# A change to a kernel

A Trainium2 kernel in raw Bass. Each change is traced through the code before it is run; then its result is given, and at the end why.

## The inputs

From the reference program:

~~~python
kernel_name = 'mk_adaln_d2_jaxref_r8_f7acf5'
~~~

The reference program's inputs, by name, type and shape:

~~~text
L0_attn_x: float32 [2, 1024, 256]
L0_attn_Wq: float32 [256, 256]
L0_attn_bq: float32 [256]
L0_attn_Wk: float32 [256, 256]
L0_attn_bk: float32 [256]
L0_attn_Wv: float32 [256, 256]
L0_attn_bv: float32 [256]
L0_ffn_gate_w: float32 [64, 256]
L0_ffn_gu_w: float32 [64, 128, 256]
L0_ffn_dp_w: float32 [64, 256, 64]
L0_ffn_sh_gate_w: float32 [64, 256]
L0_ffn_sh_up_w: float32 [64, 256]
L0_ffn_sh_down_w: float32 [256, 64]
L0_ffn_sh_gate1_w: float32 [1, 256]
L0_c: float32 [2, 256]
L0_wmod: float32 [256, 1536]
L1_attn_W_query: float32 [256, 256]
L1_attn_W_key: float32 [256, 256]
L1_attn_W_value: float32 [256, 256]
L1_attn_W_out: float32 [256, 256]
L1_attn_b_out: float32 [256]
L1_ffn_W_q: float32 [256, 128]
L1_ffn_keys: float32 [2, 64, 64]
L1_ffn_down_embed: float32 [512, 256]
L1_ffn_up_embed: float32 [512, 256]
L1_ffn_gate_w: float32 [256, 1024]
L1_ffn_up_w: float32 [256, 1024]
L1_ffn_down_w: float32 [1024, 256]
L1_c: float32 [2, 256]
L1_wmod: float32 [256, 1536]
~~~

## The kernel

This version passes the check below. Parts that the changes do not touch are left out, as marked.

~~~python
from contextlib import ExitStack
import concourse.bass as bass
from concourse import mybir
F32 = mybir.dt.float32
F32R = mybir.dt.float32r
BF16 = mybir.dt.bfloat16
U32 = mybir.dt.uint32
ALU = mybir.AluOpType
ACT = mybir.ActivationFunctionType
AX = mybir.AxisListType
P = 128
BATCH, SEQ, D = 2, 1024, 256
T = BATCH * SEQ
NT = T // P
TB = SEQ // P
KC = D // P
GW = 512
NG = T // GW
GB = SEQ // GW
# ... lines 20 to 22 left out
HEADS, HD = 16, 16
# ... lines 24 to 28 left out
HQ = 4
MASKED = -1.0e30
REPLACED = -3.0e38
# ... lines 32 to 35 left out
    shape = list(v.shape)
    shape[axis] = n
# ... lines 38 to 44 left out
def build(nc, a):
# ... lines 46 to 54 left out
    def sb(stack, name, shape, dt=F32):
        return stack.enter_context(nc.sbuf_tensor(name, shape, dt))
    with ctx:
        wt_dram = nc.dram_tensor("router_weights_t", (2 * PAIRS0, T), F32, kind="Internal").ap()
        qk_dram = nc.dram_tensor("qk_parts", (2, 3, BATCH * D, SEQ), BF16, kind="Internal").ap()
        ps = ctx.enter_context(nc.psum_tensor("ps", [P, 8, GW], F32))
# ... lines 61 to 77 left out
        ident_b = cbf[:, 0:P]
        mask_s = cbf[:, P:2 * P]
# ... lines 80 to 88 left out
        def ln_stats(g, link):
# ... lines 90 to 95 left out
            nc.vector.tensor_scalar(veps[:, 4 * g:4 * g + 4], mv[:, 4 * g:4 * g + 4, 1], EPS, None,
                                    ALU.add).then_inc(s_var, 1)
# ... lines 98 to 103 left out
        def ln_transposes(g, bank):
            for c in range(KC):
                for j in range(4):
                    last = nc.tensor.transpose(ps[:, bank + c, j * P:(j + 1) * P],
                                               xn[:, 4 * g + j, c * P:(c + 1) * P], ident)
            return last
        def ln_modulate(layer, shift, scale, g, bank):
            for c in range(KC):
                last = nc.scalar.activation(h_t[:, c, g * GW:(g + 1) * GW], ps[:, bank + c, :], ACT.Identity,
# ... lines 113 to 115 left out
        def high_h(layer, shift, scale, g, bank):
            for c in range(KC):
                last = nc.scalar.activation(h_hi[:, c, g * GW:(g + 1) * GW], ps[:, bank + c, :], ACT.Identity,
# ... lines 119 to 138 left out
        def guard(g, tmp, link):
# ... lines 140 to 142 left out
            link(nc.vector.scalar_tensor_tensor(g, tmp[0], -1.0, tmp[1], ALU.add, ALU.mult))
        def mod_finish(layer, link, src, parts):
            for part in parts:
# ... lines 146 to 148 left out
                last = nc.vector.tensor_scalar(m[:, 2:4, :], m[:, 2:4, :], 1.0, None, ALU.add)
            return last
        kept = len(held)
        with ExitStack() as st:
# ... lines 153 to 164 left out
            probs = sb(st, "probs", [P, 3, SEQ])
            probs_t = sb(st, "probs_t", [P, 2, SEQ])
# ... lines 167 to 180 left out
            with nc.Block() as block:
# ... lines 182 to 225 left out
                def _(dve):
# ... lines 227 to 243 left out
                    for g in range(NG):
# ... lines 245 to 249 left out
                        for m in range(KC):
                            dve.wait_ge(s_proj, 6 * g + 2 + m + 1)
                            nc.vector.tensor_scalar(kt[:, m, g * GW:(g + 1) * GW], ps[:, 4 + m, :],
                                                    bqk[:, 1, m:m + 1], None, ALU.add).then_inc(s_pev_d, 1)
# ... lines 254 to 325 left out
            s_sc, s_mx, s_exp, s_pt, s_ptd, s_pta, s_av, s_out = [sem(n) for n in
# ... lines 327 to 329 left out
            with nc.Block() as block:
# ... lines 331 to 334 left out
                def _(pe):
                    def scores(t):
# ... lines 337 to 340 left out
                        for lo in range(0, n, GW):
                            w = min(GW, n - lo)
                            out = ps[:, 2 * (t % 2) + lo // GW, 0:w]
                            diag = lo + w == n
                            for k in range(KC):
                                last = nc.tensor.matmul(out, qt[:, k, t * P:(t + 1) * P],
                                                        kt[:, k, b * SEQ + lo:b * SEQ + lo + w],
                                                        start=k == 0, stop=k == KC - 1 and not diag)
                            if diag:
                                last = nc.tensor.matmul(out[:, w - P:w], ident_b, mask_s, start=False, stop=True)
# ... lines 351 to 388 left out
                def _(act):
                    for t in range(NT + 1):
                        if t < NT:
                            n = (t % TB + 1) * P
                            act.wait_ge(s_mx, t + 1)
                            if t >= 3:
                                act.wait_ge(s_pt, pt_count(t - 2) - 1)
                            nc.scalar.activation(probs[:, t % 3, 0:n],
                                                 ps[:, 2 * (t % 2):2 * (t % 2) + 2, :].rearrange("p a n -> p (a n)")[:, 0:n],
                                                 ACT.Exp, bias=nmx[:, t:t + 1], scale=D ** -0.5,
                                                 accum_out=zs[:, t:t + 1]).then_inc(s_exp, 1)
# ... lines 400 to 407 left out
                def _(dve):
                    link = chain("b_dve", dve)
                    def output(u):
                        dve.wait_ge(s_av, u + 1)
                        link(nc.vector.scalar_tensor_tensor(att[:, u % 2, :], ps[:, 6 + u % 2, 0:D],
                                                            rz[:, u:u + 1], bv[:, :], ALU.mult, ALU.add))
                        link(nc.vector.tensor_tensor(att2[:, u % 2, :], att[:, u % 2, :], ga[:, u // TB, :], ALU.mult))
                        nc.vector.tensor_tensor(x_tok[:, u, :], x_tok[:, u, :], att2[:, u % 2, :],
                                                ALU.add).then_inc(s_out, 1)
                    for t in range(NT + 1):
                        if t < NT:
                            n = (t % TB + 1) * P
                            dve.wait_ge(s_sc, t + 1)
                            link(nc.vector.reduce_max(
                                mx[:, t:t + 1],
                                ps[:, 2 * (t % 2):2 * (t % 2) + 2, :].rearrange("p a n -> p (a n)")[:, 0:n], AX.X))
                            nc.vector.tensor_scalar(nmx[:, t:t + 1], mx[:, t:t + 1], -(D ** -0.5), None,
                                                    ALU.mult).then_inc(s_mx, 1)
# ... lines 426 to 441 left out
        rzb0 = sb(ctx, "rzb0", [P, KC, SEQ])
# ... lines 443 to 445 left out
        with ExitStack() as st:
# ... lines 447 to 459 left out
            with nc.Block() as block:
# ... lines 461 to 503 left out
                def _(dve):
                    link = chain("c_dve", dve)
                    def choose(g):
# ... lines 507 to 513 left out
                        for t in range(4 * g, 4 * g + 4):
                            last = nc.vector.match_replace(lrep[:, t, :], top[:, t, :], lg[:, t, 0:E0], REPLACED)
                        link(last)
                        link(nc.vector.tensor_tensor(sel[:, ts, :], lrep[:, ts, :], lg[:, ts, 0:E0], ALU.not_equal))
                    def weigh(g):
                        ts = slice(4 * g, 4 * g + 4)
                        dve.wait_ge(s_exd, g + 1)
                        nc.vector.tensor_scalar(esg[:, ts], esg[:, ts], 1.0, None, ALU.add)
                        link(nc.vector.tensor_tensor(ex[:, ts, :], ex[:, ts, :], sel[:, ts, :], ALU.mult))
                        link(nc.vector.tensor_reduce(zsum[:, ts], ex[:, ts, :], AX.X, ALU.add))
# ... lines 524 to 585 left out
        def ffn(tag, layer, pairs, w_ap, weighted, raw_in, side=None):
            with ExitStack() as st:
# ... lines 588 to 592 left out
                wbc = sb(st, f"{tag}_wbc", [P, 3, SEQ]) if weighted else None
# ... lines 594 to 598 left out
                out_t = sb(st, f"{tag}_out", [P, KC, SEQ])
                wb_in = [S(f"wb{i}") for i in range(3)]
                s_whi, s_wlo, s_gu, s_silu, s_t, s_int, s_ihi, s_ilo, s_dn, s_acc, s_tr, s_add = [S(n) for n in
                    ("whi", "wlo", "gu", "silu", "t", "int", "ihi", "ilo", "dn", "acc", "tr", "add")]
# ... lines 603 to 613 left out
                with nc.Block() as block:
                    @block.sync
                    def _(sp):
                        def load(b, q, slot):
# ... lines 618 to 625 left out
                            if weighted:
# ... lines 627 to 633 left out
                                for e in range(2):
                                    row = wt_dram[bass.ds(rows_at[e], 1), b * SEQ:(b + 1) * SEQ]
                                    sp.dma_start(wbc[e * (P // 2):(e + 1) * (P // 2), slot, :],
                                                 row.to_broadcast([P // 2, SEQ])).then_inc(wb_in[slot], 16)
# ... lines 638 to 646 left out
                    def _(pe):
                        def gate_up(b, u, s):
                            slot, g = s // 2, s % 2
                            cols = slice(b * SEQ + g * GW, b * SEQ + (g + 1) * GW)
# ... lines 651 to 765 left out
                    def _(dve):
# ... lines 767 to 778 left out
                        def add_back(b):
                            for t in range(TB):
                                dve.wait_ge(s_tr, b * TB + t + 1)
                                nc.vector.tensor_tensor(x_tok[:, b * TB + t, :], ps[:, 4 + t % 4, 0:D],
                                                        x_tok[:, b * TB + t, :], ALU.add).then_inc(s_add, 1)
# ... lines 784 to 842 left out
        KR = 6 * HD
        KM = KR + 3
# ... lines 845 to 854 left out
        with ExitStack() as vst:
            vs = sb(vst, "v_ones", [P, NU, TB, 2 * HD])
            qk = sb(vst, "qk", [P, 2, 2 * HQ, SEQ], BF16)
            qk_t = h_t[:, :, :].bitcast(BF16).rearrange("p k (s h n) -> p (k s) h n", s=1, h=HQ)
            qs = [qk[:, 0, 0:HQ, :], qk[:, 0, HQ:, :], qk_t[:, 0]]
            ks = [qk[:, 1, 0:HQ, :], qk[:, 1, HQ:, :], qk_t[:, 1]]
            mparts = sb(vst, "mparts", [P, 3 * HQ * TB], BF16)
            mrow = sb(vst, "mrow", [3 * HQ * TB, P], BF16)
            parts = sb(vst, "parts", [P, 4, 3, GW], BF16)
            part1, part2, part3 = [parts[:, :, n, :] for n in range(3)]
            qk_in = [sem(f"f_qk{i}") for i in range(3)]
            s_sts = [sem(f"e_st{i}") for i in range(4)]
            def load_qk(sp, v):
                slot = v % 3
                rows = qk_dram.rearrange("w n (u d) t -> w n d u t", d=HD)
                for r, n in ((0, 3), (3, 2), (5, 1)):
                    for i in range(n):
                        at = slice((r + i) * HD, (r + i + 1) * HD)
                        sp.dma_start(qs[slot][at, :, :],
                                     rows[0, i, :, v * HQ:(v + 1) * HQ, :]).then_inc(qk_in[slot], 16)
                        sp.dma_start(ks[slot][at, :, :],
                                     rows[1, 3 - n, :, v * HQ:(v + 1) * HQ, :]).then_inc(qk_in[slot], 16)
            with ExitStack() as st:
# ... lines 878 to 885 left out
                with nc.Block() as block:
                    @block.sync
                    def _(sp):
                        for j in range(NJ):
                            g, w, m = j // 4, (j // 2) % 2, j % 2
                            b, col = g // GB, (g % GB) * GW
                            if j == 8:
                                for i in range(4):
                                    sp.wait_ge(s_sts[i], 16 * 2)
# ... lines 895 to 898 left out
                            sp.dma_start(qk_dram[w, :, b * D + m * P:b * D + (m + 1) * P, col:col + GW]
                                         .rearrange("n p c -> p n c"), parts[:, j % 4]).then_inc(s_sts[j % 4], 16)
                    @block.scalar
                    def _(act):
# ... lines 903 to 910 left out
                        for g in range(NG):
                            if g + 1 < NG:
                                modulate(g + 1)
                            for j in range(4 * g, 4 * g + 4):
                                act.wait_ge(s_proj, 6 * g + j % 4 + 1)
                                if j >= 4:
                                    act.wait_ge(s_sts[j % 4], 16 * (j // 4))
# ... lines 918 to 925 left out
                    def _(dve):
# ... lines 927 to 932 left out
                        nc.vector.memset(qk[KR:KM, 1, :, :], 1.0)
# ... lines 934 to 938 left out
                                dve.wait_ge(s_p1, j + 1)
                                if j >= 4:
                                    dve.wait_ge(s_p3, j - 3)
                                nc.vector.tensor_tensor(rest[:, j % 4, :], ps[:, 2 + j % 4, :], part1[:, j % 4, :],
                                                        ALU.subtract).then_inc(s_rest, 1)
                    @block.gpsimd
                    def _(pool):
                        ln_pool(pool, 2, range(2))
                        low_h(pool, 0, s_h).then_inc(s_hlo, 1)
                        for g in range(NG):
                            if g + 2 < NG:
                                ln_pool(pool, 2, (g + 2,))
                            if g + 1 < NG:
                                low_h(pool, g + 1, s_h).then_inc(s_hlo, 1)
                            for j in range(4 * g, 4 * g + 4):
                                pool.wait_ge(s_p2, j + 1)
                                nc.gpsimd.tensor_tensor(part3[:, j % 4, :], rest[:, j % 4, :], part2[:, j % 4, :],
                                                        ALU.subtract).then_inc(s_p3, 1)
                    @block.tensor
                    def _(pe):
                        pe.wait_ge(s_ln, 1)
                        ln_transposes(0, 0).then_inc(s_lnt, 1)
                        for g in range(NG):
                            pe.wait_ge(s_h, g + 1)
                            for w in range(2):
                                for m in range(KC):
                                    if g:
                                        pe.wait_ge(s_p1, 4 * (g - 1) + 2 * w + m + 1)
                                        pe.wait_ge(s_rest, 4 * (g - 1) + 2 * w + m + 1)
                                    for n, wt in enumerate((wq_hi, wq_lo)):
                                        for k in range(KC):
                                            nc.tensor.matmul(ps[:, 2 + 2 * w + m, :], wt[:, w, k, m * P:(m + 1) * P],
                                                             h_hi[:, k, g * GW:(g + 1) * GW],
                                                             start=n == 0 and k == 0, stop=False)
                            if g + 1 < NG:
                                pe.wait_ge(s_ln, g + 2)
                                ln_transposes(g + 1, 0).then_inc(s_lnt, 1)
                            pe.wait_ge(s_hlo, g + 1)
                            for w in range(2):
                                for m in range(KC):
                                    for k in range(KC):
                                        last = nc.tensor.matmul(ps[:, 2 + 2 * w + m, :], wq_hi[:, w, k, m * P:(m + 1) * P],
                                                                h_lo[:, k, g * GW:(g + 1) * GW],
                                                                start=False, stop=k == KC - 1)
                                    last.then_inc(s_proj, 1)
                            for m in range(2):
                                if g:
                                    pe.wait_ge(s_v, 4 * (g - 1) + 2 * m + 2)
                                for i in range(2):
                                    t = 4 * g + 2 * m + i
                                    for n, (h, wt) in enumerate(((h_hi, wq_hi), (h_hi, wq_lo), (h_lo, wq_hi))):
                                        for k in range(KC):
                                            last = nc.tensor.matmul(ps[:, 6 + m, i * D:(i + 1) * D],
                                                                    h[:, k, t * P:(t + 1) * P], wt[:, 2, k, :],
                                                                    start=n == 0 and k == 0, stop=n == 2 and k == KC - 1)
                                last.then_inc(s_proj, 1)
            with ExitStack() as st:
                tiles = [(0, j) for j in range(4)] + [(1, j) for j in range(8)]
                NTI = len(tiles)
                STEPS = NTI * HQ
                LAG = 2
                EARLY, LATE_ROWS = 10, 3
                entries = []
                for v in range(NV + 1):
                    for n in range(HQ * TB):
                        if v < NV:
                            entries.append((v, n))
                        if v and n == LATE_ROWS:
                            entries.append((v - 1, HQ * TB))
                place = {e: n for n, e in enumerate(entries)}
                ahead = place[0, HQ * TB] + 1 + EARLY
                due = [min(len(entries), ahead + (s + 1) * (HQ * TB + 1) // STEPS) for s in range(NV * STEPS)]
                p_pre = xn[:, :, :].rearrange("p (r a) d -> p r (a d)", a=2)
                p_post = rzb0[:, :, :].rearrange("p k (r n) -> p (k r) n", n=GW)
                diagonal = [n for n, (g, j) in enumerate(tiles) if j >= 4 * g]
                def p_tiles(at):
                    n = (at % 3) * HQ
                    return p_pre[:, n:n + HQ, :] if n < 8 else p_post
                def p_tile(at, h):
                    n = (at % 3) * HQ + h
# ... lines 1019 to 1024 stand in the diff
                s_cst = [sem("f_cst0"), sem("f_cst1")]
                def width(n):
                    g, j = tiles[n]
                    return (4 * g + 4 - max(4 * g, j)) * P
                with nc.Block() as block:
                    @block.sync
                    def _(sp):
                        def rows(v):
                            slot = v % 3
                            sp.wait_ge(s_mx, place[v, HQ * TB] + 1)
                            sp.dma_start(qs[slot][KR:KM, :, :].rearrange("p h (i q) -> p (h i) q", q=P),
                                         mrow[:, :]).then_inc(s_rows, 16)
                        def store(v):
                            b = v // (NV // BATCH)
                            sp.wait_ge(s_cx, 2 * (v + 1))
                            for h in range(HQ):
                                u = (v * HQ + h) % HEADS
                                at = slice((u % TB) * HD, (u % TB + 1) * HD)
                                k = u // TB
                                for dst, r in ((cxt, 32 * h), (zb, 32 * h + HD)):
                                    sp.dma_start(dst[at, k, b * SEQ:(b + 1) * SEQ].bitcast(F32),
                                                 cx[r:r + HD, v % 2, :]).then_inc(s_cst[v % 2], 16)
                        for i in range(4):
                            sp.wait_ge(s_sts[i], 16 * NG)
                        load_qk(sp, 2)
                        sp.dma_start(wo[:, :, :], a["wo1"].rearrange("(k p) n -> p k n", p=P)).then_inc(s_wo, 16)
                        sp.dma_start(bo[:, :], a["bo1"]).then_inc(s_wo, 16)
                        rows(0)
                        for v in range(NV):
                            if v and v + 2 < NV:
                                sp.wait_ge(s_st, v * STEPS)
                                load_qk(sp, v + 2)
                            if v:
                                store(v - 1)
                            if v + 1 < NV:
                                rows(v + 1)
                        store(NV - 1)
                    @block.gpsimd
                    def _(pool):
                        for v in range(NV):
                            for n in diagonal:
                                at = v * NTI + n
                                pool.wait_ge(s_exp, (at + 1) * HQ)
                                here = p_tiles(at)[:, :, 0:P]
                                nc.gpsimd.affine_select(here, here, pattern=[[0, HQ], [1, P]], base=0,
                                                        channel_multiplier=-1, compare_op=ALU.is_ge,
                                                        fill=0.0).then_inc(s_msk, 1)
                    @block.tensor
                    def _(pe):
                        def max_item(v, n):
                            at = place[v, n]
                            bank = 2 * (at % 2)
                            if at >= 2:
                                pe.wait_ge(s_mx, at - 1)
                            if n == HQ * TB:
                                pe.wait_ge(s_mp, v + 1)
                                nc.tensor.transpose(ps[0:3 * HQ * TB, bank, 0:64].bitcast(BF16), mparts[:, :],
                                                    ident_b).then_inc(s_si, 1)
                                return
                            if n == 0:
                                pe.wait_ge(qk_in[v % 3], 12 * 16 * (v // 3 + 1))
                            h, i = divmod(n, TB)
# ... lines 1087 to 1098 stand in the diff
                            q0 = max(4 * g, j)
                            wd = width(n)
                            s = (v * NTI + n) * HQ + h
                            if n == 0 and h == 0:
                                pe.wait_ge(s_rows, 16 * (v + 1))
                            if s == 2 * STEPS:
                                pe.wait_ge(s_fill, 1)
                            if s >= 2:
                                pe.wait_ge(s_exp, s - 1)
                            out = ps[:, 4 + s % 2, 0:wd]
                            last = nc.tensor.matmul(out, ks[v % 3][0:KM, h, j * P:(j + 1) * P],
                                                    qs[v % 3][0:KM, h, q0 * P:q0 * P + wd], start=True, stop=True)
                            last.then_inc(s_st, 1)
                        def av_tiles(at):
                            v, n = divmod(at, NTI)
                            g, j = tiles[n]
                            off = (max(4 * g, j) - 4 * g) * P
                            if j == 0 and v:
                                pe.wait_ge(s_cx, 2 * (v - 1) + g + 1)
                            if n in diagonal:
                                pe.wait_ge(s_msk, v * len(diagonal) + diagonal.index(n) + 1)
                            else:
                                pe.wait_ge(s_exp, (at + 1) * HQ)
                            for h in range(HQ):
                                last = nc.tensor.matmul(ps[32 * h:32 * h + 32, 6 + g, off:GW], vs[:, v * HQ + h, j, :],
                                                        p_tile(at, h)[:, 0:GW - off],
                                                        start=j == 0, stop=j == 4 * g + 3)
                            last.then_inc(s_av, 1)
                        done = ahead
                        for e in entries[0:ahead]:
                            max_item(*e)
                        for at in range(NV * NTI):
                            v, n = divmod(at, NTI)
                            for h in range(HQ):
                                st_tile(v, n, h)
                                for e in entries[done:due[at * HQ + h]]:
                                    max_item(*e)
                                done = max(done, due[at * HQ + h])
                            if at >= LAG:
                                av_tiles(at - LAG)
                        for at in range(NV * NTI - LAG, NV * NTI):
                            av_tiles(at)
                    @block.scalar
                    def _(act):
                        def context(v, g):
                            act.wait_ge(s_av, v * NTI + (4 if g == 0 else NTI))
                            if g == 0 and v >= 2:
                                act.wait_ge(s_cst[v % 2], STORED * (v // 2))
                            nc.scalar.copy(cx[:, v % 2, g * GW:(g + 1) * GW], ps[:, 6 + g, :]).then_inc(s_cx, 1)
                        for at in range(NV * NTI):
                            v, n = divmod(at, NTI)
                            w = width(n)
                            if n == LAG + 1 and v:
                                context(v - 1, 1)
                            if n == LAG + 5:
                                context(v, 0)
                            if at >= 3:
                                act.wait_ge(s_av, at - 2)
                            for h in range(HQ):
                                s = at * HQ + h
                                act.wait_ge(s_st, s + 1)
                                nc.scalar.activation(p_tile(at, h)[:, 0:w], ps[:, 4 + s % 2, 0:w], ACT.Exp,
                                                     scale=HD ** -0.5).then_inc(s_exp, 1)
                        context(NV - 1, 1)
                    @block.vector
                    def _(dve):
                        def maximum(v, n):
                            at = place[v, n]
                            bank = 2 * (at % 2)
                            dve.wait_ge(s_si, at + 1)
                            if n == HQ * TB:
                                if v:
                                    dve.wait_ge(s_rows, 16 * v)
                                nc.vector.tensor_copy(mrow[:, :], ps[0:3 * HQ * TB, bank, 0:64].bitcast(BF16))\
                                    .then_inc(s_mx, 1)
# ... lines 1174 to 1188 stand in the diff
                            link(nc.vector.tensor_scalar(part[0], m, -1.0, None, ALU.mult), 0)
# ... lines 1190 to 1196 stand in the diff
                                minus_max(v)
                        dve.wait_ge(s_st, (NV - 2) * STEPS)
                        for i in range(2):
                            dve.wait_ge(s_cst[i], STORED * (NV // BATCH // 2))
                        link = chain("f_norm", dve)
                        for g in range(GB):
                            normed(g, link)
        with ExitStack() as keep:
            de = sb(keep, "de_t", [P, KC, NEXP])
            ue = sb(keep, "ue", [P, NEXP // P, D])
            us = sb(keep, "us", [P, NT, NA + NKEY + 1])
            ud = sb(keep, "ud", [P, NT, NA + NKEY])
            with ExitStack() as mid:
                rt = sb(mid, "rt", [P, NT, 2, NKEY])
                with ExitStack() as st:
                    wq = sb(st, "wq_r", [P, KC, R1])
                    keys = sb(st, "keys", [P, 2, NKEY])
                    qr = sb(st, "qr", [P, T])
                    out_t = sb(st, "att_out_t", [P, 2, KC, GW])
                    bg = sb(st, "bias_gate", [P, KC, BATCH])
                    s_w, s_emb, s_bg, s_o, s_gate, s_tr, s_add, s_cn, s_ln, s_lnt, \
                        s_h, s_hhi, s_q, s_qe, s_r, s_rea, s_red = [sem(f"g_{n}") for n in
                            ("w", "embed", "bias", "o", "gate", "tr", "add", "norm",
                             "ln", "lnt", "h", "h_hi", "q", "qe", "r", "re_act", "re_dve")]
                    score_bank = [0, 4, 0, 4, 0, 4, 2, 6]
                    def score_banks(n):
                        return ps[:, score_bank[n]:score_bank[n] + 2, 0:2 * NKEY].rearrange("p h (t k) -> p h t k", t=2)
                    raw_in_mlp = [sem(f"i_raw{i}") for i in range(3)]
                    with nc.Block() as block:
                        @block.sync
                        def _(sp):
                            sp.dma_start(wq[:, :, :], a["wq_r"].rearrange("(k p) n -> p k n", p=P)).then_inc(s_w, 16)
                            for half in range(2):
                                sp.dma_start(keys[half * 64:(half + 1) * 64, :, :],
                                             a["keys"].rearrange("t d k -> d t k")).then_inc(s_w, 16)
                            sp.dma_start(de[:, :, :], a["de_t"].rearrange("(k p) e -> p k e", p=P)).then_inc(s_emb, 16)
                            sp.dma_start(ue[:, :, :], a["ue"].rearrange("(e p) h -> p e h", p=P)).then_inc(s_emb, 16)
                            for i in range(2):
                                sp.wait_ge(s_cst[i], STORED * (NV // 2))
                            for q in range(3):
                                sp.dma_start(raw[:, q, :], a["mlp"][q * P:(q + 1) * P, :]).then_inc(raw_in_mlp[q], 16)
                            sp.wait_ge(s_emb, 32)
                        @block.scalar
                        def _(act):
                            def routed(n):
                                act.wait_ge(s_r, n + 1)
                                nc.scalar.copy(rt[:, 2 * n:2 * n + 2, :, :], score_banks(n)).then_inc(s_rea, 1)
                            act.wait_ge(s_bg, 1)
                            for g in range(NG + 2):
                                if g < NG:
                                    act.wait_ge(s_o, g + 1)
                                    if g >= 2:
                                        act.wait_ge(s_tr, 2 * (g - 1))
                                    for m in range(KC):
                                        last = nc.scalar.activation(out_t[:, g % 2, m, :], ps[:, m, :], ACT.Identity,
                                                                    bias=bg[:, m, g // GB:g // GB + 1],
                                                                    scale=mod_col(1, GATE_A, m, g // GB))
                                    last.then_inc(s_gate, 1)
                                if g >= 2:
                                    act.wait_ge(s_q, g - 1)
                                    nc.scalar.copy(qr[:, (g - 2) * GW:(g - 1) * GW], ps[:, 2 + g % 2, :]).then_inc(s_qe, 1)
                                if g == NG:
                                    for n in range(TB // 2):
                                        routed(n)
                                if 1 <= g <= NG:
                                    act.wait_ge(s_lnt, g)
                                    ln_modulate(1, SHIFT_B, SCALE_B, g - 1, 6).then_inc(s_h, 1)
                                    high_h(1, SHIFT_B, SCALE_B, g - 1, 6).then_inc(s_hhi, 1)
                            for n in range(TB // 2 + 1, TB, 2):
                                routed(n)
                        @block.vector
                        def _(dve):
                            link = chain("g_dve", dve)
                            dve.wait_ge(s_wo, 32)
                            nc.vector.tensor_tensor(bg[:, :, :], modc[:, 1, GATE_A * KC:(GATE_A + 1) * KC, :],
                                                    bc(bo[:, :], 2, BATCH), ALU.mult).then_inc(s_bg, 1)
                            for i in range(2):
                                dve.wait_ge(s_cst[i], STORED * (NV // 2))
                            normed(GB, link).then_inc(s_cn, 1)
                            for g in range(NG):
                                for i in range(2):
                                    dve.wait_ge(s_tr, 2 * g + i + 1)
                                    t = 4 * g + 2 * i
                                    last = nc.vector.tensor_tensor(x_tok[:, t:t + 2, :],
                                                                   ps[:, 4 + i, :].rearrange("p (t d) -> p t d", t=2),
                                                                   x_tok[:, t:t + 2, :], ALU.add)
# ... lines 1283 to 1297 left out
                        def _(pe):
                            def scores(n):
                                if 2 <= n < 6:
                                    pe.wait_ge(s_rea, n - 1)
                                for half in range(2):
                                    for w in range(2):
                                        r = slice(half * 64, half * 64 + 64)
                                        last = nc.tensor.matmul(
                                            ps[:, score_bank[n] + half, w * NKEY:(w + 1) * NKEY],
                                            qr[r, w * SEQ + n * P:w * SEQ + (n + 1) * P], keys[r, w, :],
# ... lines 1308 to 1310 left out
                            for g in range(NG + 2):
# ... lines 1312 to 1343 left out
                                if g < NG:
                                    pe.wait_ge(s_gate, g + 1)
                                    for i in range(2):
                                        if g:
                                            pe.wait_ge(s_add, 2 * (g - 1) + i + 1)
                                        for t in range(2):
                                            for c in range(KC):
                                                at = (2 * i + t) * P
                                                last = nc.tensor.transpose(
                                                    ps[:, 4 + i, t * D + c * P:t * D + (c + 1) * P],
                                                    out_t[:, g % 2, c, at:at + P], ident)
# ... lines 1355 to 1386 left out
                def route_dve(dve, k):
# ... lines 1388 to 1400 left out
                    elif k == 4:
                        nc.vector.tensor_copy(idf[:, :, :, :], ids[:, :, :, :])
                        for t in range(NT):
                            last = nc.vector.tensor_tensor(cand[:, t], bc(srt[:, t, 0, :], 2, TOPK),
                                                           bc(srt[:, t, 1, :], 1, TOPK), ALU.add)
# ... lines 1406 to 1410 left out
                    elif k == 6:
                        for t in range(NT):
                            last = nc.vector.match_replace(csel[:, t].rearrange("p i j -> p (i j)"), ctop[:, t, :],
                                                           cand[:, t].rearrange("p i j -> p (i j)"), REPLACED)
# ... lines 1415 to 1419 left out
                    elif k == 8:
                        link(nc.vector.tensor_reduce(cntj[:, :, :], csel, AX.X, ALU.add))
# ... lines 1422 to 1430 left out
                    elif k == 11:
                        link(nc.vector.tensor_reduce(ud[:, :, 0:NA], eqa, AX.X, ALU.add))
                    elif k < RANKS + NT:
# ... lines 1434 to 1437 left out
                        link(nc.vector.tensor_reduce(ud[:, t, NA:], eq[:, :, :], AX.X, ALU.add))
                        if t == NT - 1:
                            dve.wait_ge(s_ce, 1)
                            link(nc.vector.tensor_tensor(flat(cprob), flat(cprob), flat(csel), ALU.mult))
                            link(nc.vector.tensor_reduce(rowp[:, :, :], cprob, AX.X, ALU.add))
                            nc.vector.tensor_reduce(zc[:, :], rowp[:, :, :], AX.X, ALU.add).then_inc(s_zd, 1)
                    elif k == RANKS + NT:
# ... lines 1445 to 1448 left out
                        link(nc.vector.tensor_reduce(far_s[:, :], far[:, :, :], AX.X, ALU.add))
# ... lines 1450 to 1459 left out
            with ExitStack() as st:
# ... lines 1461 to 1476 left out
                s_sc, s_silu, s_cf, s_chi, s_clo, s_up, s_oe, s_tr, s_add, s_store = [sem(f"j_{n}") for n in
                    ("sc", "silu", "cf", "chi", "clo", "up", "oe", "tr", "add", "store")]
                ROWS = NA + NKEY + 1
                with nc.Block() as block:
# ... lines 1481 to 1522 left out
                    def _(dve):
# ... lines 1524 to 1537 left out
                        for j in range(units):
# ... lines 1539 to 1546 left out
                            if e == NE - 1:
                                dve.wait_ge(s_pe, j - 2)
                                nc.vector.tensor_tensor(pexp[:, 0, cols], ps[:, 6 + g % 2, :], pexp[:, 0, cols],
                                                        ALU.add).then_inc(s_far, 1)
# ... lines 1551 to 1560 left out
                        def add(g):
                            for t in range(4 * g, 4 * g + 4):
                                dve.wait_ge(s_tr, t + 1)
                                nc.vector.tensor_tensor(x_tok[:, t, :], ps[:, 6 + t % 2, 0:D], x_tok[:, t, :],
                                                        ALU.add).then_inc(s_add, 1)
                        for u in range(units):
# ... lines 1567 to 1576 left out
                            if e == 3 and g:
                                add(g - 1)
                        low(units - 1)
                        finish(NG - 1)
                        add(NG - 1)
# ... lines 1582 to 1697 left out
def kernel(**inputs):
# ... lines 1699 to 1703 left out
    aps["out"] = nc.dram_tensor("out_x", (BATCH, SEQ, D), F32, kind="ExternalOutput").ap()
# ... lines 1705 to 1707 left out
~~~

## The check

Each version is built for the chip and then run in the instruction-level simulator with its race detector on. The run must end, and the outputs must be finite and agree with the reference within bounds. A version can fail by a data race, a semaphore race, a deadlock, NaN or inf, wrong values, a read of memory that it has not written, or a refusal by the build. The simulator fills memory that was never written with NaN and refuses most reads of bytes that still belong to an earlier tile. The race detector takes semaphore waits and drains, with what follows from them, as order. Queue order serves between TensorE's matmuls and transposes, except in the row-tile case below; on another engine it does not order a compute instruction's write after an earlier compute instruction's read, whatever the distance. It also counts as data races, when nothing orders them, two engines on one PSUM bank and 32-partition quadrant, reads included; two matmuls from different row tiles of one tiling mode into one bank and quadrant; and two Pool instructions in which different Q7 cores both read or both write the same 16 partitions, the cores being counted from each operand's start partition. A wait on an engine's compute instruction covers its earlier compute instructions. Most reads of SBUF or PSUM bytes last written under another tensor's name are refused, padding included.

## Change 1, to the kernel above

~~~diff
--- before.py
+++ after.py
@@ -1019,6 +1019,8 @@
                     return p_pre[:, n, :] if n < 8 else p_post[:, n - 8, :]
                 hmax = sb(st, "hmax", [P, 2, HQ * TB])
                 hrest = sb(st, "hrest", [P, HQ * TB])
+                causal = sb(st, "causal", [P, SEQ])
+                masked = parts[:, :, :, :].rearrange("p a n c -> p (a n c)").bitcast(F32).rearrange("p (a n) -> p a n", n=SEQ)
                 cx = raw[:, :, :].rearrange("p q n -> p (q n)")[:, 0:2 * SEQ].rearrange("p (a n) -> p a n", a=2)
                 s_si, s_mx, s_dch, s_mp, s_rows, s_st, s_exp, s_av, s_cx, s_fill, s_msk = [sem(f"f_{n}") for n in
                     ("s", "mx", "dve", "mp", "rows", "st", "exp", "av", "cx", "fill", "msk")]
@@ -1087,12 +1089,9 @@
                             k = (i + 1) * P
                             for lo in range(0, k, GW):
                                 wd = min(GW, k - lo)
-                                diag = lo + wd == k
                                 out = ps[:, bank + lo // GW, 0:wd]
                                 last = nc.tensor.matmul(out, qs[v % 3][0:KR, h, i * P:(i + 1) * P],
-                                                        ks[v % 3][0:KR, h, lo:lo + wd], start=True, stop=not diag)
-                                if diag:
-                                    last = nc.tensor.matmul(out[:, wd - P:wd], ident_b, mask_s, start=False, stop=True)
+                                                        ks[v % 3][0:KR, h, lo:lo + wd], start=True, stop=True)
                             last.then_inc(s_si, 1)
                         def st_tile(v, n, h):
                             g, j = tiles[n]
@@ -1174,15 +1173,18 @@
                                 return
                             i = n % TB
                             k = (i + 1) * P
-                            nc.vector.reduce_max(hmax[:, v % 2, n:n + 1],
-                                                 ps[:, bank:bank + 2, :].rearrange("p a n -> p (a n)")[:, 0:k],
-                                                 AX.X).then_inc(s_mx, 1)
+                            if at >= 3:
+                                dve.wait_ge(s_mx, at - 2)
+                            nc.vector.tensor_tensor_reduce(
+                                masked[:, at % 3, 0:k], ps[:, bank:bank + 2, :].rearrange("p a n -> p (a n)")[:, 0:k],
+                                causal[:, SEQ - k:SEQ], 1.0, REPLACED, ALU.add, ALU.max,
+                                accum_out=hmax[:, v % 2, n:n + 1]).then_inc(s_mx, 1)
                         def minus_max(v):
                             m = hmax[:, v % 2, :]
                             part = [mparts[:, n * HQ * TB:(n + 1) * HQ * TB] for n in range(3)]
                             def link(ins, k):
                                 ins.then_inc(s_dch, 1)
-                                dve.wait_ge(s_dch, 3 * v + k + 1)
+                                dve.wait_ge(s_dch, 3 * v + k + 2)
                             dve.wait_ge(s_mx, place[v, HQ * TB - 1] + 1)
                             if v:
                                 dve.wait_ge(s_si, place[v - 1, HQ * TB] + 1)
@@ -1190,7 +1192,12 @@
                             link(nc.vector.scalar_tensor_tensor(hrest[:, :], m, -1.0, part[0], ALU.mult, ALU.subtract), 1)
                             link(nc.vector.tensor_copy(part[1], hrest[:, :]), 2)
                             nc.vector.tensor_tensor(part[2], hrest[:, :], part[1], ALU.subtract).then_inc(s_mp, 1)
+                        nc.vector.memset(causal[:, 0:SEQ - P], 0.0)
+                        nc.vector.tensor_copy(causal[:, SEQ - P:SEQ], mask_s).then_inc(s_dch, 1)
+                        dve.wait_ge(s_dch, 1)
                         nc.vector.memset(ks[2][KR:KM, :, :], 1.0).then_inc(s_fill, 1)
+                        for i in range(4):
+                            dve.wait_ge(s_sts[i], 16 * NG)
                         for v, n in entries:
                             maximum(v, n)
                             if n == HQ * TB - 1:
~~~

### Trace

1. Hunks in order.
 - Hunk 1 adds `causal` [P, 1024] F32 on `st`, and `masked`, a [P, 3, 1024] F32 view of `parts`.
 - Hunk 2 drops the mask matmul from `max_item`. Each score matmul now has start and stop True on `ps` banks 0 to 3.
 - Hunk 3 replaces `reduce_max` by `tensor_tensor_reduce`, which writes `masked[:, at % 3, 0:k]` and `hmax`. It adds a wait on `s_mx`, and the `s_dch` target grows by 1.
 - Hunk 4 fills `causal` with a memset and a copy of `mask_s`, with one `s_dch` increment and a wait. It also adds four waits on `s_sts` before the entries loop.

2. Shapes of the view. `parts` is [P, 4, 3, 512] BF16, so 6144 elements or 12288 bytes per partition. Bitcast to F32 that is 3072 elements, which is 3 slots of 1024. The largest `k` is (7 + 1) * 128 = 1024, so slot 2 ends at 3072, exactly the end. The view has full rows and partition dim 0, so no access leaves the tensor.

3. Space. `causal` adds 4096 bytes on `st`, beside `hmax` (2 * 32 * 4 = 256) and `hrest` (128): 4480 in all. The base total lies in left-out lines and cannot be formed. The previous scope on top of the same `vst` uses `rest[:, j % 4, :]` with GW columns, 8192 bytes if it is F32 and allocated there, and seems to use weight buffers too. Its declaration is left out. If `rest` is in that scope, the peak there already exceeds this one. Nothing printed points to an overflow.

4. Is `causal` written before it is read, under its own name? The memset covers columns 0 to 895. The copy covers 896 to 1023, [P, 128] from BF16 `mask_s` = `cbf[:, P:2 * P]`. The union is the full row. The copy carries `then_inc(s_dch, 1)` and `dve.wait_ge(s_dch, 1)` follows. The memset has no increment, but it is earlier on the same engine, and a wait on an engine's compute instruction covers its earlier compute instructions. The read-after-write hazard of VectorE that the Trainium skill's VectorE page warns of is therefore closed by that wait.

5. Does VectorE have an order behind the load of `mask_s`? TensorE used it in `scores` in a much earlier block, and `cbf` is never rewritten in the printed lines. The block boundaries between stand between that load and this read. The load's own wait is in left-out lines.

6. Is the mask the same arithmetic? The removed matmul put `ident_b`^T times `mask_s`, that is `mask_s` itself, onto the last 128 columns of 0:k. Now `causal[:, SEQ - k:SEQ]` has k columns, whose last 128 are `mask_s` and whose others are 0.
 - For i = 0, k = 128: columns 896:1024, mask only.
 - For i = 4, k = 640: columns 384:1024, 512 zeros then the mask.
 - For i = 7, k = 1024: columns 0:1024.
 The add gives score + mask in fp32. The initial value -3.0e38 lies below every masked sum near -1e30, and the diagonal is unmasked, so the row maximum equals the old one. With scale 1.0 nothing else moves.

7. PSUM coverage. For k = 640 the loop writes bank+0 columns 0:512 and bank+1 columns 0:128. The read flattens two banks and takes 0:640, all written by this item. For k = 384 only bank+0 columns 0:384 are written and read. Each output region is opened by start=True, and K = 96 rows in one matmul needs no accumulation, so stop=True with no follower is complete. `last.then_inc(s_si, 1)` still sits on the last score matmul, and matmuls complete in order.

8. Operand rules. The new instruction has one PSUM tensor input (`ps`) and one SBUF input (`causal`). The Trainium skill's PSUM page allows at most one PSUM tensor input, so this is legal. Outputs are F32 in SBUF: `masked` and a [P, 1] column of `hmax`. All start at partition 0, so no quadrant mismatch arises. The positional order (scale, initial scalar, op0, op1) fits the values 1.0, REPLACED, add, max. The Trainium skill does not state that signature.

9. Write after write on `masked`. Item `at` uses slot at % 3.
 - at = 0, 1, 2: first uses, no earlier writer in this block.
 - at = 3: waits `s_mx` >= 1, which is met by item 0's completion.
 - Middle, at = 100: waits for 98, i.e. items 0 to 97 done, and slot 100 % 3 = 1 was used by 97.
 - Items with n == HQ * TB return before the wait, yet their copy also increments `s_mx` once, so the count stays one per item. If `at - 3` was such an item, the previous slot user is at - 6, covered as well.
 - Last item: same arithmetic.
 All increments of `s_mx` come from VectorE in order, so no other increment can meet the wait. Nothing reads `masked`.

10. Old users of `parts`. The preceding block's store DMAs read `parts[:, j % 4]`, and a DMA can outlive the block. NJ at four per g with NG = 4 is 16 stores, four per semaphore: 64 = 16 * NG. The added `dve.wait_ge(s_sts[i], 16 * NG)` for all four sits before the first `maximum`. It is the full final count, as the DMA page requires, so partial completions cannot satisfy it. The writers of the parts (ScalarE, VectorE, Pool) precede those DMAs.

11. Could anything later in this block touch `parts`? P tiles live in `xn` and `rzb0`, `cx` in `raw`, and slot 2 of q and k in `h_t`. `mparts` is its own tensor. `cxt` and `zb` come from left-out lines. No printed line places them in `parts`, which is allocated after lines 845 to 854.

12. The `s_dch` count. The setup gives 1. For v = 0, links k = 0, 1, 2 make the value 2, 3, 4 and the waits are 3 * 0 + k + 2 = 2, 3, 4. For v = 3: before it 1 + 9 = 10, waits 11, 12, 13. For the last v = NV - 1 the base is 1 + 3v, the same form. An unchanged +1 would have been one too low; the edit matches.

13. Does `hmax` stay ordered? `minus_max(v)` waits on `s_mx` at `place[v, HQ * TB - 1] + 1`, which is attached to the accumulating instruction, and covers all earlier columns. The rewrite of half v % 2 at v + 2 follows links whose waits covered the reads of `m`.

14. TensorE against VectorE on banks 0 to 3. `pe.wait_ge(s_mx, at - 1)` means item at - 2, the last user of the same bank pair, has been read. The new instruction's PSUM read ends before its increment. ScalarE and the other matmuls use banks 4 to 7.

15. Deadlock. VectorE's new `s_sts` waits depend only on DMAs already issued in the earlier block. `s_fill` is raised before them. The `s_mx` self-wait names items already issued. The cycle TensorE to `s_si` to VectorE to `s_mx` is unchanged.

16. Weighing. The riskiest new access is the write into `masked` over `parts`, closed against the stores by `dve.wait_ge(s_sts[i], 16 * NG)` and against itself by `dve.wait_ge(s_mx, at - 2)`. What remains is the unseen space total and the builder's acceptance of the new instruction. The forecast is a pass.

Verdict before the run: it passes the check (chance of passing: 82 in 100).

### Result

The version passed the check. It also gave the right result on a Trainium2 chip.

## Why change 1 passed

A near version failed with a data race:

~~~text
RaceCondition: Single-core race (core 0)
WRITE(parts) without proper synchronization with prior op READ(parts) that updates e_st0 to 64, but this WRITE only waited on e_st0 >= 48 since its last clear or decrement (16 increments before that are not counted). The prior op is SDMA packets on HWDGE queue of SP (qSPDynamicHW) engines 0,1,2,3,4,5,6,7,8,9,10,11,12,13,14,15 (#258 on engine 0).
[cut]
~~~

From that version to this one:

~~~diff
--- before.py
+++ after.py
@@ -1197,4 +1197,6 @@
                         dve.wait_ge(s_dch, 1)
                         nc.vector.memset(ks[2][KR:KM, :, :], 1.0).then_inc(s_fill, 1)
+                        for i in range(4):
+                            dve.wait_ge(s_sts[i], 16 * NG)
                         for v, n in entries:
                             maximum(v, n)
~~~

The riskiest point is the reuse of `parts`. In the preceding block SP stores `parts[:, j % 4]` to `qk_dram` by DMA, and each `s_sts[j % 4]` rises by 16 four times, to 64. The last wait printed there on the compute side is ScalarE's `act.wait_ge(s_sts[j % 4], 16 * (j // 4))`, which reaches 48 for j = 12 to 15. So the last store of each slot may still be reading when the next block starts. SP waits for 64 before `load_qk(sp, 2)`, but that does not order VectorE.

`masked` is a view of the same bytes, and VectorE writes it from the first maximum on. The near version lacked the four waits. Its message names a WRITE to `parts` that waited only for `e_st0 >= 48` against a DMA READ that brings it to 64. The writer is not named; it is likely the first `tensor_tensor_reduce`. The added `dve.wait_ge(s_sts[i], 16 * NG)` requires 64 on all four semaphores.

The rule that a DMA's data counts as finished only at its full increment is on the Trainium skill's DMA page; the message applies it to the read. Reuse within the block is held by `dve.wait_ge(s_mx, at - 2)`, since item `at - 3` last held that slot, or `at - 6` where `at - 3` is an item with n == HQ * TB, which does not write `masked`.

The trace in hindsight. The forecast was right. Step 10 decided it: sixteen stores, four per semaphore, 64 = 16 * NG, with the waits placed before the first `maximum`. The near version's message shows the same gap, 48 against 64. Steps 9 and 12 recount correctly: at = 100 waits for 98, and v = 3 waits for 11, 12 and 13. No step that the forecast rests on is false. Step 10 lists VectorE among the writers of `parts` without support: the printed lines of that block show it only reading `part1` and writing the result to `rest`.

The pass settles two open doubts: the space total of step 3 and the builder's acceptance of `tensor_tensor_reduce` in step 8. Step 3 rested on the unseen declaration of `rest`, step 5 on the unseen load of `cbf`, and step 11 on the unseen places of `cxt` and `zb`. The run on the chip gave the right result as well.

To carry over. When a buffer that SP's DMAs read in an earlier block becomes scratch for a compute engine, a safe order behind those reads is that this engine, before its first write, waits for the final count of every semaphore those DMAs raise, or is ordered behind another engine's wait for that final count; a block boundary alone or another engine's wait for the last but one count is not enough.
